# A change to a kernel

A Trainium2 kernel in raw Bass for eight cores. Each change is traced through the code before it is run; then its result is given, and at the end why.

## The inputs

From the reference program:

~~~python
kernel_name = 'mk_prb_d1_jaxref_1024_563fd7'
~~~

The reference program's inputs, by name, type and shape, before any split over the cores:

~~~text
L0_attn_x: float32 [8, 8192, 1024]
L0_attn_Wp: float32 [1024, 3072]
L0_attn_bp: float32 [3072]
L0_attn_Wu: float32 [1024, 1024]
L0_attn_bu: float32 [1024]
L0_attn_Wo: float32 [1024, 1024]
L0_attn_bo: float32 [1024]
L0_ffn_slot_init: float32 [64, 1024]
L0_ffn_w1: float32 [2048, 512]
L0_ffn_b1: float32 [512]
L0_ffn_w2: float32 [512, 64]
L0_ffn_b2: float32 [64]
L0_ffn_tau: float32 [1]
L0_ffn_Wih: float32 [3072, 1024]
L0_ffn_Whh: float32 [3072, 1024]
L0_ffn_bih: float32 [3072]
L0_ffn_bhh: float32 [3072]
L0_ffn_wq: float32 [1024, 256]
L0_ffn_bq: float32 [256]
L0_ffn_wk: float32 [1024, 256]
L0_ffn_bk: float32 [256]
L0_ffn_wv: float32 [1024, 1024]
L0_ffn_bv: float32 [1024]
L0_ffn_ln_g: float32 [1024]
L0_ffn_ln_b: float32 [1024]
L0_ffn_wvp: float32 [1024, 1024]
L0_ffn_bvp: float32 [1024]
L0_ffn_wo: float32 [1024, 1024]
L0_ffn_bo: float32 [1024]
~~~

## The kernel

This version passes the check below. Parts that the changes do not touch are left out, as marked.

~~~python
import numpy as np
import ml_dtypes
from contextlib import ExitStack
import concourse.bass as bass
import concourse.mybir as mybir
from concourse.bass_utils import run_bass_kernel_spmd
from concourse.hw_specs import get_activation_tables
def _act_set_idx(nc, funcs):
    for idx, fs in enumerate(get_activation_tables(nc.m.arch).values()):
        if all(f in fs for f in funcs):
            return idx
    raise ValueError(f"no activation table set contains {funcs}")
def _load_tab(eng, idx):
    return eng.add_instruction(mybir.InstLoadActFuncSet(
        name=eng.bass.get_next_instruction_name(),
        act_func_set_id=idx, ins=[], outs=[]))
F32 = mybir.dt.float32
BF16 = mybir.dt.bfloat16
AF = mybir.ActivationFunctionType
ALU = mybir.AluOpType
AX = mybir.AxisListType
T = 8192
TP = 512
NPH = T // TP
TPT = TP // 128
ND = 8
EPS = 1e-5
DQS = float(256 ** -0.5)
ORDER = [NPH - 2, NPH - 1] + list(range(NPH - 2))
NSPILL = NPH - 2
ROUTE = [max(12 + 6 * p, 8 * (p - 2) + 2) for p in range(NPH)]
NORM = {1: (3, 5, 6), 2: (9, 11, 12)}
# ... lines 33 to 35 left out
GH = (5, 7, 9)
NXB = 5
NYB = 5
BIAS_SEL = [((0, 6), 64), ((1, 7), 64), ((2, 8), 64), ((3, 9), 64),
# ... lines 40 to 43 left out
BIAS_ROWS = 18
CPACK = 64 + 128 + 57 + 64
BIAS_OFF = [sum(w for _, w in BIAS_SEL[:i]) for i in range(len(BIAS_SEL) + 1)]
SEMS = (
# ... lines 48 to 53 left out
    + [f"st_o{i}" for i in range(NXB)] + ["st_last"]
    + ["pe_s0T", "pe_bh", "pe_xT", "pe_h", "pe_l", "pe_slot", "pe_aT", "pe_w", "pe_k", "pe_u",
       "pe_gh", "pe_den", "pe_siT", "pe_gi", "pe_snT", "pe_qk", "pe_sc", "pe_atT", "pe_v",
       "pe_c", "pe_st", "pe_yT", "pe_svT", "pe_svw", "pe_o"]
    + ["ve_pre", "ve_s0f", "ve_smf", "ve_biash", "ve_mom", "ve_xnf", "ve_l", "ve_max8",
       "ve_alpha", "ve_b", "ve_ys", "ve_gh", "ve_den", "ve_si", "ve_sif", "ve_rz", "ve_nin",
       "ve_snew", "ve_snf", "ve_scmax", "ve_attn", "ve_atT", "ve_y", "ve_yvar", "ve_y0",
       "ve_ylnf", "ve_svT", "ve_add"]
    + ["se_tau", "se_ln", "se_rs", "se_exps", "se_hf", "se_aT", "se_g", "se_s",
       "se_rz", "se_n", "se_qk", "se_scexp", "se_v", "se_yst", "se_yrst", "se_svw"]
)
def turns(p):
    return 64 * ((p - 2) // 3 + 1)
def w_bank(g):
    return g % 4
def sync_program(sy, t, sem):
    def load_x(p):
        for h in range(2):
            if p >= 1:
                sy.wait_ge(sem["se_ln"], 4 * (p - 1) + 2 * h + 2)
            sy.dma_start(out=t.x_sl[:, h, :, :],
                         in_=t.i_x[p * TP + h * 256:p * TP + (h + 1) * 256, :]
                         .rearrange("(n p) d -> p n d", p=128)).then_inc(sem[f"ld_x{h}"], 16)
    def transpose_xn(p):
        sy.wait_ge(sem["se_ln"], 4 * p + 4)
        if p >= 3:
            sy.wait_ge(sem["pe_u"], (p - 2) * ND)
            sy.wait_ge(sem["pe_h"], (p - 2) * 4)
        for i in range(TPT):
            sy.dma_start_transpose(out=t.xn_f[:, p % 3, :, i * 128:(i + 1) * 128],
                                   in_=t.xn_tm[:, p % 3, i, :]).then_inc(sem[f"ld_xf{p % 3}"], 16)
    sy.dma_start(out=t.cpack, in_=t.i_cpack).then_inc(sem["ld_const"], 16)
    load_x(0)
    sy.wait_ge(sem["ld_wp1"], 16)
    load_x(1)
    load_x(2)
    sy.dma_start(out=t.bias_s, in_=t.i_sel).then_inc(sem["ld_rows"], 16)
    sy.dma_start(out=t.s0_h[0:64, :], in_=t.i_slot[:, 0:512]).then_inc(sem["ld_rows"], 16)
    sy.dma_start(out=t.s0_h[64:128, :], in_=t.i_slot[:, 512:1024]).then_inc(sem["ld_rows"], 16)
    for J in range(NPH * ND):
        ph, j = divmod(J, ND)
        for q in range(2, NPH):
            if NORM[q][2] == J:
                transpose_xn(q)
                if q + 1 < NPH:
                    load_x(q + 1)
        if j == ND - 1 and ph < NSPILL:
            sy.wait_ge(sem["ve_ys"], ph * ND + ND)
            sy.dma_start(out=t.d_ys[ph], in_=t.ys[:, ph % 2, :, :]).then_inc(
                sem[f"st_ys{ph % 2}"], 16)
    def load_xo(n):
        q = ORDER[n]
        for h in range(2):
            sy.dma_start(out=t.xo[n % NXB][:, 2 * h:2 * h + 2, :],
                         in_=t.i_x[q * TP + h * 256:q * TP + (h + 1) * 256, :]
                         .rearrange("(n p) d -> p n d", p=128)).then_inc(
                sem[f"ld_xo{n % NXB}"], 16)
    def load_ys(n):
        sy.dma_start(out=t.yo[n % NYB], in_=t.d_ys[ORDER[n]]).then_inc(sem[f"ld_ys{n % NYB}"], 16)
# ... lines 113 to 134 left out
def gpsimd_program(gp, t, sem):
# ... lines 136 to 141 left out
        gp.dma_start(out=t.wp[:, j], in_=t.i_wp_pk[:, j * 3072:(j + 1) * 3072]).then_inc(
            sem[f"ld_wp{j}"], 16)
    gp.wait_ge(sem["ld_wp6"], 16)
    gp.dma_start(out=t.s0_bf[0:64, :], in_=t.i_slot[:, 0:512]).then_inc(sem["ld_s0"], 16)
    gp.dma_start(out=t.s0_bf[64:128, :], in_=t.i_slot[:, 512:1024]).then_inc(sem["ld_s0"], 16)
    gp.dma_start(out=t.cw[:, 0], in_=t.i_w1s_pk.rearrange("p (k f) -> p k f", k=ND)).then_inc(
        sem["ld_w1s"], 16)
    gp.dma_start(out=t.w1t, in_=t.i_w1t_pk.rearrange("p (k f) -> p k f", k=ND)).then_inc(
        sem["ld_w1t"], 16)
    gp.dma_start(out=t.w2, in_=t.i_w2_pk.rearrange("p (k f) -> p k f", k=4)).then_inc(
        sem["ld_w2"], 16)
    gp.dma_start(out=t.bias_t[0:6, :], in_=t.i_bih.rearrange("(a b) -> a b", a=6)).then_inc(
        sem["ld_bias"], 16)
    gp.dma_start(out=t.bias_t[6:12, :], in_=t.i_bhh.rearrange("(a b) -> a b", a=6)).then_inc(
        sem["ld_bias"], 16)
    gp.dma_start(out=t.bias_t[12:14, :], in_=t.i_bv.rearrange("(a b) -> a b", a=2)).then_inc(
        sem["ld_bias"], 16)
    gp.dma_start(out=t.bias_t[14:16, :], in_=t.i_bo.rearrange("(a b) -> a b", a=2)).then_inc(
        sem["ld_bias"], 16)
    gp.dma_start(out=t.bias_t[16:18, :], in_=t.i_bof.rearrange("(a b) -> a b", a=2)).then_inc(
        sem["ld_bias"], 16)
    def jt(ap, i):
        return ap.rearrange("p (jt k f) -> p jt k f", jt=6, k=ND)[:, i]
    def pair(ap, i):
        for f in range(2):
            gp.dma_start(out=t.cw[:, f], in_=jt(ap, 2 * i + f)).then_inc(sem[f"ld_cw{f}"], 16)
# ... lines 168 to 171 left out
    gp.wait_ge(sem["ld_xf1"], turns(7))
    pair(t.i_Whh_pk, 1)
    gp.wait_ge(sem["pe_gh"], 2)
    gp.wait_ge(sem["ld_xf0"], turns(9))
    pair(t.i_Whh_pk, 2)
    gp.wait_ge(sem["pe_gh"], 3)
    gp.wait_ge(sem["ld_xf1"], turns(10))
    pair(t.i_Wih_pk, 0)
    gp.wait_ge(sem["pe_slot"], 14)
    gp.wait_ge(sem["ld_xf2"], turns(14))
    gp.dma_start(out=t.tw, in_=jt(t.i_Wih_pk, 4)).then_inc(sem["ld_tw"], 16)
    gp.wait_ge(sem["se_ln"], NPH * 4)
    gp.wait_ge(sem["ld_xf0"], turns(15))
    for i in range(2):
        gp.dma_start(out=t.xw[:, i], in_=jt(t.i_Wih_pk, 2 + i)).then_inc(sem[f"ld_xw{i}"], 16)
    gp.wait_ge(sem["pe_h"], NPH * 4)
    gp.dma_start(out=t.wqk[:, :, 0:256], in_=t.i_wq_pk.rearrange("p (k f) -> p k f", k=ND)
                 ).then_inc(sem["ld_wqk"], 16)
    gp.dma_start(out=t.wqk[:, :, 256:512], in_=t.i_wk_pk.rearrange("p (k f) -> p k f", k=ND)
                 ).then_inc(sem["ld_wqk"], 16)
    gp.wait_ge(sem["pe_u"], 14 * ND)
    gp.dma_start(out=t.xn_f[:, 1], in_=jt(t.i_Wih_pk, 5)).then_inc(sem["ld_fw"], 16)
    wv = t.i_wv_pk.rearrange("p (k f c) -> p k f c", k=ND, f=2)
    gp.wait_ge(sem["pe_slot"], 15)
    gp.dma_start(out=t.wv[0], in_=wv[:, :, 0]).then_inc(sem["ld_wv"], 16)
    gp.wait_ge(sem["pe_slot"], NPH)
    gp.dma_start(out=t.wv[1], in_=wv[:, :, 1]).then_inc(sem["ld_wv"], 16)
    gp.wait_ge(sem["pe_gi"], 3)
    gp.dma_start(out=t.wvp, in_=t.i_wvp_pk.rearrange("p (k f) -> p k f", k=ND)).then_inc(
        sem["ld_wvp"], 16)
    gp.dma_start(out=t.wo2, in_=t.i_wo2_pk.rearrange("p (k f) -> p k f", k=ND)).then_inc(
        sem["ld_wo2"], 16)
    gp.wait_ge(sem["pe_u"], 15 * ND)
    gp.dma_start(out=t.Wo, in_=t.i_Wo_pk.rearrange("p (k f) -> p k f", k=ND)).then_inc(
        sem["ld_Wo"], 16)
def tensor_program(pe, t, sem):
    W, X, S = t.bank[0:4], t.bank[5:8], t.bank[4]
    Xb = [x.bitcast(BF16) for x in X]
    def xn_transposes(p, i):
        if 4 * p + i >= 2:
            pe.wait_ge(sem["ve_xnf"], 4 * p + i - 1)
        pe.wait_ge(sem["se_ln"], 4 * p + i + 1)
        for k in range(ND):
            mm = pe.transpose(Xb[i % 2][:, k * 128:(k + 1) * 128],
                              t.xn_tm[:, p, i, k * 128:(k + 1) * 128], t.ident)
        mm.then_inc(sem["pe_xT"], 1)
    def slot_init_T():
        pe.wait_ge(sem["ld_s0"], 32)
        for c in range(4):
            mm = pe.transpose(Xb[2][:, c * 128:(c + 1) * 128], t.s0_bf[:, c * 128:(c + 1) * 128],
                              t.ident)
        mm.then_inc(sem["pe_s0T"], 1)
    def slot_mean():
        pe.wait_ge(sem["ld_w1s"], 16)
        pe.wait_ge(sem["ve_smf"], 1)
        for jh in range(4):
            for k in range(ND):
                mm = pe.matmul(X[1][:, jh:jh + 1], t.cw[:, 0, k, jh * 128:(jh + 1) * 128],
                               t.sm_fb[:, k % 4, k // 4:k // 4 + 1], start=(k == 0),
                               stop=(k == ND - 1))
        mm.then_inc(sem["pe_bh"], 1)
    def slots(p):
        pe.wait_ge(sem["ve_alpha"], p + 1)
        for i in range(TPT):
            for f in range(2):
                mm = pe.matmul(S[f * 64:(f + 1) * 64, :], t.al_bf[:, i, :],
                               t.xn_tm[:, p % 3, i, f * 512:(f + 1) * 512],
                               start=(p == 0 and i == 0), stop=(p == NPH - 1 and i == TPT - 1))
        mm.then_inc(sem["pe_slot"], 1)
        pe.wait_ge(sem["se_hf"], p * 4 + 3)
        if p in GH:
            pe.wait_ge(sem["ve_gh"], GH.index(p) + 1)
        for a in range(2):
            mm = pe.transpose(Xb[1][:, a * 128:(a + 1) * 128],
                              t.al_bf[:, 2 * a:2 * a + 2, :].rearrange("p a s -> p (a s)"),
                              t.ident)
        mm.then_inc(sem["pe_aT"], 1)
    def xn_landed(p):
        if p < 2:
            pe.wait_ge(sem["ve_xnf"], 4 * p + 4)
        else:
            pe.wait_ge(sem[f"ld_xf{p % 3}"], turns(p))
    def hidden(p, jh):
        if jh == 0:
            if p == 0:
                pe.wait_ge(sem["ld_w1t"], 16)
                pe.wait_ge(sem["ve_s0f"], 1)
            else:
                pe.wait_ge(sem["se_hf"], p * 4)
            xn_landed(p)
        elif jh == 1:
            if p >= 1:
                pe.wait_ge(sem["ve_l"], p)
        elif jh == 2:
            if p == 0:
                pe.wait_ge(sem["ve_biash"], 1)
            else:
                pe.wait_ge(sem["se_aT"], p)
        else:
            pe.wait_ge(sem["se_hf"], p * 4 + 1)
        x = (2, 0, 1, 2)[jh]
        for k in range(ND):
            mm = pe.matmul(X[x], t.w1t[:, k, jh * 128:(jh + 1) * 128], t.xn_f[:, p % 3, k, :],
                           start=(k == 0), stop=(k == ND - 1))
        mm.then_inc(sem["pe_h"], 1)
    def logits(p):
        if p == 0:
            pe.wait_ge(sem["ld_w2"], 16)
        pe.wait_ge(sem["se_hf"], p * 4 + 4)
        for i in range(TPT):
            for kh in range(4):
                mm = pe.matmul(X[0][:, i * 64:(i + 1) * 64], t.h_f[:, kh, i * 128:(i + 1) * 128],
                               t.w2[:, kh, :], start=(kh == 0), stop=(kh == 3))
        mm.then_inc(sem["pe_l"], 1)
    def gate_group(ph, j, c):
        g = ph * 24 + 3 * j + c
        if ph == 0 and c == 0:
            pe.wait_ge(sem[f"ld_wp{j}"], 16)
        if j == 0 and c == 0:
            xn_landed(ph)
        if g >= 4:
            pe.wait_ge(sem[("se_g", "se_s", "ve_b")[(g - 4) % 3]], (g - 4) // 3 + 1)
        for k in range(ND):
            mm = pe.matmul(W[w_bank(g)], t.wp[:, j].rearrange("p (c k m) -> p c k m", c=3, k=ND)[:, c, k],
                           t.xn_f[:, ph % 3, k, :], start=(k == 0), stop=(k == ND - 1))
        mm.then_inc(sem[("pe_w", "pe_k", "pe_u")[c]], 1)
    def bias(ps, which, stop=True):
        rows, w = BIAS_SEL[which]
        return pe.matmul(ps, t.bias_s[:, BIAS_OFF[which]:BIAS_OFF[which] + w], t.bias_t,
                         start=False, stop=stop)
    def slot_hidden(gate):
        pe.wait_ge(sem["se_hf"], GH[gate] * 4 + 3)
        if gate == 0:
            pe.wait_ge(sem["ld_bias"], 16 * 5)
# ... lines 306 to 316 left out
    def st_den():
        pe.wait_ge(sem["ve_den"], 1)
        pe.wait_ge(sem["ve_l"], NPH)
        pe.matmul(X[0][:, 0:1], t.pair_m, t.den, start=True, stop=True).then_inc(sem["pe_den"], 1)
    def st_si_T():
        pe.wait_ge(sem["ve_si"], 1)
        for c in range(4):
            mm = pe.transpose(Xb[1][:, c * 128:(c + 1) * 128], t.tb[:, c * 128:(c + 1) * 128], t.ident)
        mm.then_inc(sem["pe_siT"], 1)
    def st_gi(gate):
# ... lines 327 to 338 left out
        for k in range(ND):
            for f in range(2):
                mm = pe.matmul(X[gate][f * 64:(f + 1) * 64, :],
                               t.fT[:, k % 4, (k // 4) * 64:(k // 4 + 1) * 64], w[f][:, k, :],
                               start=(k == 0), stop=(k == ND - 1 and gate < 2))
        if gate == 2:
            for f in range(2):
                mm = bias(X[2][f * 64:(f + 1) * 64, :], 6 + f)
        mm.then_inc(sem["pe_gi"], 1)
    def st_snew_T():
        pe.wait_ge(sem["ve_snew"], 1)
        for c in range(4):
            mm = pe.transpose(Xb[0][:, c * 128:(c + 1) * 128], t.tb[:, c * 128:(c + 1) * 128], t.ident)
        mm.then_inc(sem["pe_snT"], 1)
    def st_qk():
        pe.wait_ge(sem["ve_snf"], 1)
        pe.wait_ge(sem["ld_wqk"], 32)
        for m in range(2):
            for dq in range(2):
                for k in range(ND):
                    mm = pe.matmul(X[1][:, m * 128 + dq * 64:m * 128 + (dq + 1) * 64],
                                   t.wqk[:, k, m * 256 + dq * 128:m * 256 + (dq + 1) * 128],
                                   t.snf[:, k % 4, (k // 4) * 64:(k // 4 + 1) * 64],
                                   start=(k == 0), stop=(k == ND - 1))
        mm.then_inc(sem["pe_qk"], 1)
    def st_scores():
        pe.wait_ge(sem["se_qk"], 1)
        for dq in range(2):
            mm = pe.matmul(X[2][0:64, 0:64], t.q_bf[:, dq, :], t.k_bf[:, dq, :],
                           start=(dq == 0), stop=(dq == 1))
        mm.then_inc(sem["pe_sc"], 1)
    def st_v():
        pe.wait_ge(sem["ld_wv"], 32)
        for k in range(ND):
            for f in range(2):
                pe.matmul(X[0][f * 64:(f + 1) * 64, :],
                          t.snf[:, k % 4, (k // 4) * 64:(k // 4 + 1) * 64],
                          t.wv[f][:, k, :], start=(k == 0), stop=False)
        for f in range(2):
            mm = bias(X[0][f * 64:(f + 1) * 64, :], 8 + f)
        mm.then_inc(sem["pe_v"], 1)
    def st_attn_T():
        pe.wait_ge(sem["ve_attn"], 1)
        pe.transpose(Xb[2][:, 0:64], t.attn[:, :, :].rearrange("p a s -> p (a s)"),
                     t.ident[0:64, 0:64]).then_inc(sem["pe_atT"], 1)
    def st_comm():
        pe.wait_ge(sem["ve_atT"], 1)
        pe.wait_ge(sem["se_v"], 1)
        pe.matmul(X[1][0:64, :], t.attnT[0:64, :], t.v_bf[0:64, :], start=True, stop=True)
        pe.matmul(X[2][64:128, :], t.attnT[64:128, :], t.v_bf[64:128, :],
                  start=True, stop=True).then_inc(sem["pe_c"], 1)
    def st_y_stats():
        pe.wait_ge(sem["se_yst"], 1)
        pe.matmul(X[0][:, 0:2], t.pair_m, t.yst, start=True, stop=True).then_inc(sem["pe_st"], 1)
    def st_y_T():
        pe.wait_ge(sem["ve_y0"], 1)
        for c in range(4):
            mm = pe.transpose(Xb[1][:, c * 128:(c + 1) * 128], t.tb[:, c * 128:(c + 1) * 128], t.ident)
        mm.then_inc(sem["pe_yT"], 1)
    def st_sv():
        pe.wait_ge(sem["ve_ylnf"], 1)
        pe.wait_ge(sem["ld_wvp"], 16)
        for f in range(ND):
            for k in range(ND):
                mm = pe.matmul(X[2][:, f * 64:(f + 1) * 64], t.wvp[:, k, f * 128:(f + 1) * 128],
                               t.fT[:, k % 4, (k // 4) * 64:(k // 4 + 1) * 64],
                               start=(k == 0), stop=(k == ND - 1))
        mm.then_inc(sem["pe_svT"], 1)
    def st_svw():
        pe.wait_ge(sem["ve_svT"], 1)
        pe.wait_ge(sem["ld_wo2"], 16)
        for k in range(ND):
            for f in range(2):
                pe.matmul(X[1 + f][f * 64:(f + 1) * 64, :], t.svT[:, k, :],
                          t.wo2[:, k, f * 512:(f + 1) * 512], start=(k == 0), stop=False)
        for f in range(2):
            mm = bias(X[1 + f][f * 64:(f + 1) * 64, :], 10 + f)
        mm.then_inc(sem["pe_svw"], 1)
    pe.wait_ge(sem["ld_const"], 16)
    for i in range(TPT):
        xn_transposes(0, i)
    for ph in range(NPH):
        for j in range(ND):
            for c in range(3):
                g, J = 3 * j + c, ph * ND + j
                gate_group(ph, j, c)
                if ph == 0 and g in (21, 22):
                    xn_transposes(1, 2 * (g - 21))
                    xn_transposes(1, 2 * (g - 21) + 1)
                if ph == 1 and g == 0:
                    slot_init_T()
                if ph == 1 and g == 6:
                    slot_mean()
                if c == 2 and J - 6 in ROUTE:
                    slots(ROUTE.index(J - 6))
                if c == 1 and J in ROUTE:
                    hidden(ROUTE.index(J), 0)
                elif c == 2 and J in ROUTE:
                    hidden(ROUTE.index(J), 1)
                elif c == 0 and J - 1 in ROUTE:
                    hidden(ROUTE.index(J - 1), 2)
                elif c == 0 and J - 2 in ROUTE:
                    hidden(ROUTE.index(J - 2), 3)
                elif c == 2 and J - 2 in ROUTE:
                    logits(ROUTE.index(J - 2))
                elif c == 0 and J - 4 in ROUTE and ROUTE.index(J - 4) in GH:
                    slot_hidden(GH.index(ROUTE.index(J - 4)))
                if ph == NPH - 2:
                    if g == 5:
                        st_den()
                    elif g == 8:
                        st_si_T()
                    elif g == 11:
                        st_gi(0)
                    elif g == 12:
                        st_gi(1)
                    elif g == 13:
                        st_gi(2)
                    elif g == 21:
# ... lines 458 to 475 left out
    def free_banks(n, i):
        if n == 0 and i == 0:
            pe.wait_ge(sem["se_s"], NPH * ND)
        if n == 0 and i == 1:
            pe.wait_ge(sem["ve_b"], NPH * ND)
        if n == 0 and i == 3:
            pe.wait_ge(sem["se_svw"], 1)
        if n >= 1:
            pe.wait_ge(sem["ve_add"], (n - 1) * TPT + i + 1)
    def ys_landed(n):
        if n == 1:
            pe.wait_ge(sem["ve_ys"], NPH * ND)
        if n >= 2:
            pe.wait_ge(sem[f"ld_ys{n % NYB}"], 16 * len(range(n % NYB if n % NYB >= 2 else n % NYB + NYB,
                                                              n + 1, NYB)))
    def out_ys(n, i, first, last):
        for k in range(ND):
            for f in range(2):
                mm = pe.matmul(t.bank[2 * i + f], t.yo[n % NYB][:, k, i * 128:(i + 1) * 128],
                               t.Wo[:, k, f * 512:(f + 1) * 512], start=(first and k == 0),
                               stop=(last and k == ND - 1))
        if last:
            mm.then_inc(sem["pe_o"], 1)
    def out_ys_halves(n, i):
        for f in range(2):
            for k in range(ND):
                mm = pe.matmul(t.bank[2 * i + f], t.yo[n % NYB][:, k, i * 128:(i + 1) * 128],
                               t.Wo[:, k, f * 512:(f + 1) * 512], start=False, stop=(k == ND - 1))
            mm.then_inc(sem["pe_o"], 1)
    def out_slots(n, a, first):
        q = ORDER[n]
        for f in range(2):
            for b in range(2):
                mm = pe.matmul(t.bank[4 * a + 2 * b + f],
                               t.alT[b * 64:(b + 1) * 64, (2 * q + a) * 128:(2 * q + a + 1) * 128],
                               t.svw[b * 64:(b + 1) * 64, f * 512:(f + 1) * 512],
                               start=first, stop=not first)
                if f == 1 and not first:
                    mm.then_inc(sem["pe_o"], 1)
    pe.wait_ge(sem["ld_Wo"], 16)
# ... lines 516 to 543 left out
def vector_program(ve, t, sem):
    W, X, S = t.bank[0:4], t.bank[5:8], t.bank[4]
    Xb = [x.bitcast(BF16) for x in X]
    def stats(q, i):
        ve.wait_ge(sem[f"ld_x{i // 2}"], 16 * (q + 1))
        for c in range(2):
            ve.bn_stats(t.bn[:, i, c, :], t.x_sl[:, i // 2, i % 2, c * 512:(c + 1) * 512])
        ve.drain()
        ve.bn_aggr(t.mv[:, i, :], t.bn[:, i, :, :].rearrange("p c s -> p (c s)"))
    def moments(q, i0, i1):
        if q >= 1:
            ve.wait_ge(sem["se_rs"], q + 1)
        ve.drain()
        ve.tensor_scalar(t.nm[:, i0:i1], t.mv[:, i0:i1, 0], -1.0, None, ALU.mult)
        ve.tensor_scalar(t.vv[:, i0:i1], t.mv[:, i0:i1, 1], EPS, None, ALU.add).then_inc(
            sem["ve_mom"], 1)
    def xn_feature(p, i):
        ve.wait_ge(sem["pe_xT"], 4 * p + i + 1)
        ve.tensor_copy(t.xn_f[:, p, :, i * 128:(i + 1) * 128],
                       Xb[i % 2].rearrange("p (k n) -> p k n", k=ND)).then_inc(sem["ve_xnf"], 1)
    def constants():
        ve.wait_ge(sem["se_tau"], 1)
        ve.wait_ge(sem["ld_const"], 16)
        ve.tensor_scalar(t.invc, t.invc, 0.1, None, ALU.add)
        ve.tensor_scalar(t.bpk2, t.bpk2, -2.0, None, ALU.mult)
        ve.tensor_scalar(t.bq_c, t.bq_c, DQS, None, ALU.mult)
        ve.drain()
        ve.reciprocal(t.invc, t.invc)
        ve.drain()
        ve.tensor_scalar(t.b2_b, t.b2_b, t.invc, None, ALU.mult).then_inc(sem["ve_pre"], 1)
    def slot_mean():
        ve.wait_ge(sem["pe_s0T"], 1)
        ve.tensor_copy(t.s0f.rearrange("p c s -> p (c s)"), Xb[2][:, 0:512]).then_inc(
            sem["ve_s0f"], 1)
        ve.drain()
        ve.reduce_sum(t.sm_f, t.s0f.rearrange("p c (h s) -> p c h s", h=2), axis=AX.X)
        ve.drain()
        ve.tensor_scalar(t.sm_fb, t.sm_f, 1.0 / 64.0, None, ALU.mult).then_inc(sem["ve_smf"], 1)
    def hidden_bias():
        ve.wait_ge(sem["pe_bh"], 1)
        ve.tensor_add(t.bias_h, X[1][:, 0:4], t.b1_c).then_inc(sem["ve_biash"], 1)
    def top8(p):
        ve.wait_ge(sem["pe_l"], p + 1)
        ve.scalar_tensor_tensor(t.l_sb, X[0][:, 0:TPT * 64].rearrange("p (i s) -> p i s", i=TPT),
                                t.invc, t.b2_b[:, None, :].to_broadcast([128, TPT, 64]),
                                ALU.mult, ALU.add).then_inc(sem["ve_l"], 1)
        ve.drain()
        for i in range(TPT):
            ve.max(out=t.m18[:, i, :], in_=t.l_sb[:, i, :])
        ve.drain()
        ve.tensor_scalar(t.m1n, t.m18[:, :, 0], -1.0, None, ALU.mult).then_inc(sem["ve_max8"], 1)
    def alpha(p):
        ve.wait_ge(sem["se_exps"], p + 1)
        if p >= 1:
            ve.wait_ge(sem["pe_aT"], p)
        for i in range(TPT):
            ve.scalar_tensor_tensor(t.e_al[:, i, :], t.l_sb[:, i, :], t.m18[:, i, 7:8],
                                    t.e_al[:, i, :], ALU.is_ge, ALU.mult)
        ve.drain()
        ve.reduce_sum(t.alns, t.e_al, axis=AX.X)
        ve.drain()
        ve.reciprocal(t.alns, t.alns)
        ve.drain()
        for i in range(TPT):
            al = ve.tensor_scalar(t.al_bf[:, i, :], t.e_al[:, i, :], t.alns[:, i:i + 1], None,
                                  ALU.mult)
        al.then_inc(sem["ve_alpha"], 1)
    def recurrence(ph, j):
        g = ph * 24 + 3 * j + 2
        ve.wait_ge(sem["se_s"], ph * ND + j + 1)
        ve.drain()
        ve.scalar_tensor_tensor(t.a_sb, t.g_sb[:, j % 2, :], -2.0, t.s2_sb[:, j % 2, :],
                                ALU.mult, ALU.mult)
        ve.wait_ge(sem["pe_u"], ph * ND + j + 1)
        ve.scalar_tensor_tensor(t.b_sb, W[w_bank(g)], t.bu_c[:, j:j + 1], t.g_sb[:, j % 2, :],
                                ALU.add, ALU.mult).then_inc(sem["ve_b"], 1)
        ve.drain()
        ve.tensor_scalar(t.a_sb, t.a_sb, 1.0, None, ALU.add)
        if j == 0 and 2 <= ph and ph - 2 < NSPILL:
            ve.wait_ge(sem[f"st_ys{ph % 2}"], 16 * (ph // 2))
        ve.drain()
        ve.tensor_tensor_scan(t.ys[:, ph % 2, j, :], t.a_sb, t.b_sb,
                              0.0 if ph == 0 else t.ys[:, (ph - 1) % 2, j, TP - 1:TP],
                              ALU.mult, ALU.add).then_inc(sem["ve_ys"], 1)
    def gh_copy(gate):
        ve.wait_ge(sem["pe_gh"], gate + 1)
        ve.tensor_copy(t.gh[:, gate, :], X[1]).then_inc(sem["ve_gh"], 1)
    def st_den():
        ve.wait_ge(sem["se_aT"], NPH)
        ve.reduce_sum(t.den, t.den_p, axis=AX.X).then_inc(sem["ve_den"], 1)
    def st_si():
        ve.wait_ge(sem["pe_den"], 1)
        ve.tensor_scalar(t.den_r, X[0][:, 0:1], 1e-8, None, ALU.add)
        ve.drain()
        ve.reciprocal(t.den_r, t.den_r)
        ve.wait_ge(sem["pe_slot"], NPH)
        ve.drain()
        ve.tensor_scalar(t.tb, S, t.den_r, None, ALU.mult).then_inc(sem["ve_si"], 1)
    def st_si_f():
        ve.wait_ge(sem["pe_siT"], 1)
        ve.tensor_copy(t.fT.rearrange("p c s -> p (c s)"), Xb[1][:, 0:512]).then_inc(
            sem["ve_sif"], 1)
    def st_rz(gate):
        ve.wait_ge(sem["pe_gi"], gate + 1)
        ve.tensor_add(t.rz[:, gate, :], X[gate], t.gh[:, gate, :]).then_inc(sem["ve_rz"], 1)
    def st_n():
        ve.wait_ge(sem["se_rz"], 1)
        ve.tensor_mul(t.rz[:, 0, :], t.rz[:, 0, :], t.gh[:, 2, :])
        ve.wait_ge(sem["pe_gi"], 3)
        ve.drain()
        ve.tensor_add(t.rz[:, 0, :], t.rz[:, 0, :], X[2]).then_inc(sem["ve_nin"], 1)
    def st_snew():
        ve.wait_ge(sem["se_n"], 1)
        ve.wait_ge(sem["ld_rows"], 16 * 3)
        ve.tensor_sub(t.snew, t.s0_h, t.n_g)
        ve.drain()
        ve.tensor_mul(t.snew, t.snew, t.rz[:, 1, :])
        ve.drain()
        ve.tensor_add(t.snew, t.snew, t.n_g)
        ve.drain()
        ve.tensor_copy(t.tb, t.snew).then_inc(sem["ve_snew"], 1)
    def st_snew_f():
        ve.wait_ge(sem["pe_snT"], 1)
        ve.tensor_copy(t.snf.rearrange("p c s -> p (c s)"), Xb[0][:, 0:512]).then_inc(
            sem["ve_snf"], 1)
    def st_max():
        ve.wait_ge(sem["pe_sc"], 1)
        ve.reduce_max(t.scm, X[2][0:64, 0:64], axis=AX.X)
        ve.drain()
        ve.tensor_scalar(t.scm, t.scm, -1.0, None, ALU.mult).then_inc(sem["ve_scmax"], 1)
    def st_attn():
        ve.wait_ge(sem["se_scexp"], 1)
        ve.reciprocal(t.scs, t.scs)
        ve.drain()
        ve.tensor_scalar(t.attn[:, 0, :], t.sc, t.scs, None, ALU.mult)
        ve.tensor_scalar(t.attn[:, 1, :], t.sc, t.scs, None, ALU.mult).then_inc(sem["ve_attn"], 1)
    def st_attn_T():
        ve.wait_ge(sem["pe_atT"], 1)
        ve.tensor_copy(t.attnT, Xb[2][:, 0:64]).then_inc(sem["ve_atT"], 1)
    def st_y():
        ve.wait_ge(sem["pe_c"], 1)
        ve.tensor_add(t.snew[0:64, :], X[1][0:64, :], t.snew[0:64, :])
        ve.tensor_add(t.snew[64:128, :], X[2][64:128, :], t.snew[64:128, :]).then_inc(
            sem["ve_y"], 1)
    def st_var():
        ve.wait_ge(sem["pe_st"], 1)
        ve.tensor_scalar(t.ymu, X[0][:, 0:1], 1.0 / 1024.0, None, ALU.mult)
        ve.tensor_scalar(t.yvar, X[0][:, 1:2], 1.0 / 1024.0, EPS, ALU.mult, ALU.add)
        ve.drain()
        ve.tensor_mul(t.ytmp, t.ymu, t.ymu)
        ve.drain()
        ve.tensor_sub(t.yvar, t.yvar, t.ytmp).then_inc(sem["ve_yvar"], 1)
    def st_y0():
        ve.wait_ge(sem["se_yrst"], 1)
        ve.scalar_tensor_tensor(t.ymu, t.ymu, -1.0, t.yrst, ALU.mult, ALU.mult)
        ve.drain()
        ve.tensor_scalar(t.tb, t.snew, t.yrst, t.ymu, ALU.mult, ALU.add).then_inc(sem["ve_y0"], 1)
    def st_y_f():
        ve.wait_ge(sem["pe_yT"], 1)
        for k in range(ND):
            c, h = k % 4, k // 4
            yl = ve.tensor_scalar(t.fT[:, c, h * 64:(h + 1) * 64],
                                  Xb[1][:, c * 128 + h * 64:c * 128 + (h + 1) * 64],
                                  t.lng_c[:, k:k + 1], t.lnb_c[:, k:k + 1], ALU.mult, ALU.add)
        yl.then_inc(sem["ve_ylnf"], 1)
    def st_sv():
        ve.wait_ge(sem["pe_svT"], 1)
        for f in range(ND):
            sv = ve.tensor_scalar(t.svT[:, f, :], X[2][:, f * 64:(f + 1) * 64],
                                  t.bvp_c[:, f:f + 1], None, ALU.add)
        sv.then_inc(sem["ve_svT"], 1)
    for h in range(2):
# ... lines 716 to 722 left out
    for ph in range(NPH):
        for j in range(ND):
            J = ph * ND + j
# ... lines 726 to 734 left out
            if J == 10:
                hidden_bias()
            if J - 2 in ROUTE:
                top8(ROUTE.index(J - 2))
            if J - 4 in ROUTE:
                alpha(ROUTE.index(J - 4))
                if ROUTE.index(J - 4) in GH:
                    gh_copy(GH.index(ROUTE.index(J - 4)))
            for q in range(1, NPH):
                if NORM[q][0] == J:
# ... lines 745 to 782 left out
    for n in range(NPH):
        for i in range(TPT):
            if i == 0:
                ve.wait_ge(sem[f"ld_xo{n % NXB}"], 32 * (n // NXB + 1))
            ve.wait_ge(sem["pe_o"], n * TPT + i + 1)
            if n == NPH - 1 and i == TPT - 1:
                break
            ve.tensor_add(t.xo[n % NXB][:, i, :], t.pair[i], t.xo[n % NXB][:, i, :]).then_inc(
                sem["ve_add"], 1)
    for f in range(2):
        ve.wait_ge(sem["pe_o"], NPH * TPT + f)
        ve.tensor_add(t.xo[n % NXB][:, i, f * 512:(f + 1) * 512], t.bank[2 * i + f],
                      t.xo[n % NXB][:, i, f * 512:(f + 1) * 512]).then_inc(sem["ve_add"], 1)
def scalar_program(se, t, sem, cfg):
    TAB_LNEXP, TAB_SIG, TAB_GELU = cfg["tab_lnexp"], cfg["tab_sig"], cfg["tab_gelu"]
    W, X, S = t.bank[0:4], t.bank[5:8], t.bank[4]
    Xb = [x.bitcast(BF16) for x in X]
    def rstd(q, i0, i1):
        se.wait_ge(sem["ve_mom"], q + 2 if q >= 1 else i1 // 2)
        if q >= 1:
            se.drain()
        se.activation(t.lv[:, i0:i1], t.vv[:, i0:i1], AF.Ln)
        se.drain()
        se.activation(t.sr[:, i0:i1], t.lv[:, i0:i1], AF.Exp, scale=-0.5)
        se.drain()
        for i in range(i0, i1):
            rs = se.activation(t.smrn[:, i:i + 1], t.nm[:, i:i + 1], AF.Identity,
                               scale=t.sr[:, i:i + 1])
        rs.then_inc(sem["se_rs"], 1)
    def normalize(q, i0, i1):
        if q >= 3:
            se.wait_ge(sem["pe_slot"], q - 2)
        se.drain()
        for i in range(i0, i1):
            se.activation(t.xn_tm[:, q % 3, i, :], t.x_sl[:, i // 2, i % 2, :], AF.Identity,
                          bias=t.smrn[:, i:i + 1], scale=t.sr[:, i:i + 1]).then_inc(
                sem["se_ln"], 1)
    def exps(p):
        se.wait_ge(sem["ve_max8"], p + 1)
        if p >= 1:
            se.wait_ge(sem["ve_alpha"], p)
        for i in range(TPT):
            ex = se.activation(t.e_al[:, i, :], t.l_sb[:, i, :], AF.Exp, bias=t.m1n[:, i:i + 1])
        ex.then_inc(sem["se_exps"], 1)
    def gelu(p):
        _load_tab(se, TAB_GELU)
        for jh, x in enumerate((2, 0, 1, 2)):
            se.wait_ge(sem["pe_h"], p * 4 + jh + 1)
            if jh == 0:
                if p == 0:
                    se.wait_ge(sem["ve_biash"], 1)
                else:
                    se.wait_ge(sem["pe_l"], p)
            se.activation(t.h_f[:, jh, :], X[x], AF.Gelu, bias=t.bias_h[:, jh:jh + 1]).then_inc(
                sem["se_hf"], 1)
        _load_tab(se, TAB_SIG)
    def alpha_T(p):
        se.wait_ge(sem["pe_aT"], p + 1)
        se.activation(t.alT[:, 2 * p * 128:(2 * p + 2) * 128], Xb[1][:, 0:256], AF.Identity,
                      accum_out=t.den_p[:, p:p + 1]).then_inc(sem["se_aT"], 1)
    def gates(ph, j):
        g = ph * 24 + 3 * j
        if g == 0:
            se.wait_ge(sem["ve_pre"], 1)
        se.wait_ge(sem["pe_w"], ph * ND + j + 1)
        if g >= 6:
            se.wait_ge(sem["ve_b"], ph * ND + j - 1)
        se.activation(t.g_sb[:, j % 2, :], W[w_bank(g)], AF.Sigmoid, bias=t.bpw[:, j:j + 1]
                      ).then_inc(sem["se_g"], 1)
        se.wait_ge(sem["pe_k"], ph * ND + j + 1)
        se.activation(t.s2_sb[:, j % 2, :], W[w_bank(g + 1)], AF.Sigmoid,
                      bias=t.bpk2[:, j:j + 1], scale=-2.0).then_inc(sem["se_s"], 1)
    def st_rz():
        se.wait_ge(sem["ve_rz"], 2)
        se.activation(t.rz[:, :, :], t.rz[:, :, :], AF.Sigmoid).then_inc(sem["se_rz"], 1)
    def st_n():
        se.wait_ge(sem["ve_nin"], 1)
        se.activation(t.n_g, t.rz[:, 0, :], AF.Tanh).then_inc(sem["se_n"], 1)
    def st_qk():
        se.wait_ge(sem["pe_qk"], 1)
        for dq in range(2):
            se.activation(t.q_bf[:, dq, :], X[1][:, dq * 64:(dq + 1) * 64], AF.Identity,
                          bias=t.bq_c[:, dq:dq + 1], scale=DQS)
            kk = se.activation(t.k_bf[:, dq, :], X[1][:, 128 + dq * 64:128 + (dq + 1) * 64],
                               AF.Identity, bias=t.bk_c[:, dq:dq + 1])
        kk.then_inc(sem["se_qk"], 1)
    def st_exp():
        se.wait_ge(sem["ve_scmax"], 1)
        _load_tab(se, TAB_LNEXP)
        se.activation(t.sc, X[2][0:64, 0:64], AF.Exp, bias=t.scm, accum_out=t.scs).then_inc(
            sem["se_scexp"], 1)
        _load_tab(se, TAB_SIG)
    def st_v():
        se.wait_ge(sem["pe_v"], 1)
        se.activation(t.v_bf, X[0], AF.Identity).then_inc(sem["se_v"], 1)
    def st_y_stats():
        se.wait_ge(sem["ve_y"], 1)
        se.activation(t.dump, t.snew, AF.Identity, accum_out=t.yst[:, 0:1])
        se.drain()
        se.activation(t.dump, t.snew, AF.Square, accum_out=t.yst[:, 1:2]).then_inc(
            sem["se_yst"], 1)
    def st_y_rstd():
        se.wait_ge(sem["ve_yvar"], 1)
        _load_tab(se, TAB_LNEXP)
        se.activation(t.ytmp, t.yvar, AF.Ln)
        se.drain()
        se.activation(t.yrst, t.ytmp, AF.Exp, scale=-0.5).then_inc(sem["se_yrst"], 1)
        _load_tab(se, TAB_SIG)
    def st_svw():
        se.wait_ge(sem["pe_svw"], 1)
        for b in range(2):
            for f in range(2):
                sw = se.activation(t.svw[b * 64:(b + 1) * 64, f * 512:(f + 1) * 512],
                                   X[1 + f][f * 64:(f + 1) * 64, :], AF.Identity)
        sw.then_inc(sem["se_svw"], 1)
    _load_tab(se, TAB_SIG)
    se.wait_ge(sem["ld_const"], 16)
    se.activation(t.invc, t.tau_b, AF.Abs).then_inc(sem["se_tau"], 1)
    _load_tab(se, TAB_LNEXP)
    for h in range(2):
        rstd(0, 2 * h, 2 * h + 2)
        normalize(0, 2 * h, 2 * h + 2)
    _load_tab(se, TAB_SIG)
    for ph in range(NPH):
        for j in range(ND):
            J = ph * ND + j
            gates(ph, j)
            if J - 6 in ROUTE:
                alpha_T(ROUTE.index(J - 6))
            if J - 1 in ROUTE:
                gelu(ROUTE.index(J - 1))
            new_exps = J - 4 in ROUTE
            new_rstd = [q for q in NORM if NORM[q][1] == J]
            if new_exps or new_rstd:
                _load_tab(se, TAB_LNEXP)
                if new_exps:
                    exps(ROUTE.index(J - 4))
                for q in new_rstd:
                    rstd(q, 0, TPT)
                _load_tab(se, TAB_SIG)
            for q in range(1, NPH):
                if NORM[q][2] == J:
                    normalize(q, 0, TPT)
            if ph == NPH - 2:
                if j == 5:
                    st_rz()
                    st_n()
            if ph == NPH - 1:
                if j == 0:
                    st_qk()
                elif j == 1:
                    st_exp()
                    st_v()
# ... lines 936 to 940 left out
    for n in range(NPH):
        for i in range(TPT):
            se.wait_ge(sem["ve_add"], n * TPT + i + 1)
            if n == NPH - 1 and i == TPT - 1:
                break
            se.dma_start(out=t.o_out[ORDER[n] * TP + i * 128:ORDER[n] * TP + (i + 1) * 128, :],
# ... lines 947 to 949 left out
        se.dma_start(out=t.o_out[ORDER[n] * TP + i * 128:ORDER[n] * TP + (i + 1) * 128,
                                 f * 512:(f + 1) * 512],
                     in_=t.xo[n % NXB][:, i, f * 512:(f + 1) * 512]).then_inc(sem["st_last"], 16)
class Tensors:
    pass
def build_nc():
    nc = bass.Bass("TRN2", target_bir_lowering=False)
    cfg = {
        "tab_lnexp": _act_set_idx(nc, {AF.Ln, AF.Exp, AF.Identity, AF.Square}),
        "tab_sig": _act_set_idx(nc, {AF.Sigmoid, AF.Tanh, AF.Identity, AF.Square, AF.Abs}),
        "tab_gelu": _act_set_idx(nc, {AF.Gelu, AF.Identity}),
    }
    t = Tensors()
    def din(name, shape, dtype=F32):
        return nc.dram_tensor(name, shape, dtype, kind="ExternalInput").ap()
# ... lines 965 to 978 left out
    t.i_wv_pk = din("wv_pk", [128, 8 * 1024])
    t.i_bv = din("bv", [1024])
    t.i_wvp_pk = din("wvp_pk", [128, 8 * 1024])
    t.i_wo2_pk = din("wo2_pk", [128, 8 * 1024])
    t.i_bof = din("bof", [1024])
    t.i_cpack = din("cpack", [128, CPACK])
    t.i_sel = din("bias_sel", [BIAS_ROWS, BIAS_OFF[-1]], BF16)
    t.o_out = nc.dram_tensor("out", [T, 1024], F32, kind="ExternalOutput").ap()
    d_ys = nc.dram_tensor("ys_out", [NSPILL, 128, ND, TP], BF16, kind="Internal").ap()
    t.d_ys = [d_ys[i] for i in range(NSPILL)]
    size = {F32: 4, BF16: 2}
    place = {"next": 16512}
    def at(name, shape, dtype, offset):
        return nc.alloc_sbuf_tensor_at("sb_" + name, shape, dtype, offset=offset)
    def region(nbytes):
        off = place["next"]
        place["next"] = off + (nbytes + 31) // 32 * 32
        return off
    def new(name, shape, dtype):
        n = size[dtype]
        for s in shape[1:]:
            n *= s
        return at(name, shape, dtype, region(n))
    r_wp = region(49152)
    r_w1t = region(8192)
    r_tm = region(24576)
    r_xr = region(16384)
    r_cw = region(16384)
    r_xf = region(24576)
    r_hf = region(4096)
    t.wp = at("wp", [128, ND, 3072], BF16, r_wp)
    t.w1t = at("w1t", [128, ND, 512], BF16, r_w1t)[:]
    t.wqk = at("wqk", [128, ND, 512], BF16, r_w1t)
    t.xn_tm = at("xn_tm", [128, 3, TPT, 1024], BF16, r_tm)
    t.tw = at("tw", [128, ND, 512], BF16, r_tm + 8192)[:]
    t.wv = [at("wv0", [128, ND, 512], BF16, r_tm + 16384)[:],
            at("wv1", [128, ND, 512], BF16, r_tm)[:]]
    t.x_sl = at("x_sl", [128, 2, 2, 1024], F32, r_xr)
    t.xw = at("xw", [128, 2, ND, 512], BF16, r_xr)
    t.wo2 = at("wo2", [128, ND, 1024], BF16, r_xr)[:]
    t.cw = at("cw", [128, 2, ND, 512], BF16, r_cw)
    t.wvp = at("wvp", [128, ND, 1024], BF16, r_cw)[:]
    t.xn_f = at("xn_f", [128, 3, ND, TP], BF16, r_xf)
    t.Wo = at("Wo", [128, ND, 1024], BF16, r_xf + 8192)[:]
    t.h_f = at("h_f", [128, 4, TP], BF16, r_hf)
    t.v_bf = at("v_bf", [128, 512], BF16, r_hf)[:]
    t.svT = at("svT", [128, ND, 64], BF16, r_hf + 1024)
    t.ys = new("ys", [128, 2, ND, TP], BF16)
    t.xo = [at("xo0", [128, TPT, 1024], F32, r_tm)[:]]
    t.xo += [at(f"xo{i + 1}", [128, TPT, 1024], F32, r_wp + 16384 * i)[:] for i in range(3)]
    t.xo += [at("xo4", [128, TPT, 1024], F32, r_xr)[:]]
    t.yo = [t.ys[:, 0], t.ys[:, 1]] + [at(f"yo{i}", [128, ND, TP], BF16, off)[:] for i, off in
                                       enumerate((r_cw, r_cw + 8192, r_tm + 16384))]
    t.g_sb = new("g_sb", [128, 2, TP], F32)
    t.s2_sb = new("s2_sb", [128, 2, TP], F32)
    t.a_sb = new("a_sb", [128, TP], F32)[:]
    t.b_sb = new("b_sb", [128, TP], F32)[:]
    r_al = region(2048)
    t.l_sb = at("l_sb", [128, TPT, 64], F32, r_al)[:]
    t.e_al = at("e_al", [128, TPT, 64], F32, r_al + 1024)[:]
    t.n_g = at("n_g", [128, 512], F32, r_al)[:]
    t.dump = at("dump", [128, 512], BF16, r_al)[:]
    t.al_bf = new("al_bf", [128, TPT, 64], BF16)[:]
    t.alT = new("alT", [128, T // 2], BF16)
    t.svw = new("svw", [128, 1024], BF16)
    t.gh = new("gh", [128, 3, 512], F32)
    t.rz = new("rz", [128, 2, 512], F32)
    t.snew = new("snew", [128, 512], F32)[:]
    t.s0_h = new("s0_h", [128, 512], F32)[:]
    t.s0f = new("s0f", [128, 4, 128], BF16)[:]
    t.tb = new("tb", [128, 512], BF16)[:]
    t.s0_bf = t.tb
    t.fT = new("fT", [128, 4, 128], BF16)[:]
    t.snf = new("snf", [128, 4, 128], BF16)[:]
    t.w2 = new("w2", [128, 4, 64], BF16)[:]
    t.bias_s = new("bias_s", [BIAS_ROWS, BIAS_OFF[-1]], BF16)[:]
    t.bias_t = new("bias_t", [BIAS_ROWS, 512], BF16)[:]
    t.q_bf = new("q_bf", [128, 2, 64], BF16)
    t.k_bf = new("k_bf", [128, 2, 64], BF16)
    t.sc = new("sc", [64, 64], F32)[:]
    t.attn = new("attn", [64, 2, 64], BF16)
    t.attnT = new("attnT", [128, 64], BF16)[:]
    t.m18 = new("m18", [128, TPT, 8], F32)[:]
    t.den_p = new("den_p", [128, NPH], F32)[:]
    cols = new("cols", [128, 448], F32)
    t.cpack = cols[:, 0:CPACK]
    used = [0]
    def col(name, n, p=128):
        used[0] += n
        return cols[0:p, used[0] - n:used[0]]
    t.ident = col("ident", 64).bitcast(BF16)
    t.pair_m = col("pair_m", 128)
    t.bpw = col("bpw", 8)
    t.bpk2 = col("bpk2", 8)
# ... lines 1073 to 1089 left out
    t.mv = col("mv", TPT * 2).rearrange("p (i s) -> p i s", i=TPT)
    t.alns = col("alns", TPT)
    t.sr = col("sr", TPT)
    t.smrn = col("smrn", TPT)
# ... lines 1094 to 1102 left out
    t.sm_f = col("sm_f", 8).rearrange("p (c h) -> p c h", c=4)
    t.sm_fb = new("sm_fb", [128, 4, 2], BF16)[:]
    assert place["next"] <= 229344, place["next"]
    with ExitStack() as ctx:
        ps = [ctx.enter_context(nc.psum_tensor(f"ps{i}", [128, 1024], F32)) for i in range(4)]
        t.pair = [p[:, :] for p in ps]
        t.bank = [ps[b // 2][:, (b % 2) * 512:(b % 2 + 1) * 512] for b in range(8)]
        sem = {name: ctx.enter_context(nc.semaphore(name)) for name in SEMS}
        with nc.Block() as block:
            @block.sync
            def _(eng):
                sync_program(eng, t, sem)
            @block.gpsimd
            def _(eng):
                gpsimd_program(eng, t, sem)
            @block.tensor
            def _(eng):
                tensor_program(eng, t, sem)
            @block.vector
            def _(eng):
                vector_program(eng, t, sem)
            @block.scalar
            def _(eng):
                scalar_program(eng, t, sem, cfg)
    return nc
def make_in_maps(inputs, n_cores=8):
    x = np.ascontiguousarray(np.asarray(inputs["L0_attn_x"], dtype=np.float32))
    def f32(v):
        return np.ascontiguousarray(np.asarray(inputs[v], np.float32))
    def pk(a, k):
        return np.ascontiguousarray(
            a.reshape(k, 128, -1).transpose(1, 0, 2).reshape(128, -1))
    def cpk(a, k):
        return np.ascontiguousarray(a.reshape(k, 128).T)
    def jtpk(a):
        return np.ascontiguousarray(
            a.reshape(8, 128, 6, 512).transpose(1, 2, 0, 3).reshape(128, -1))
# ... lines 1140 to 1148 left out
    words = [np.eye(128, dtype=ml_dtypes.bfloat16).view(np.float32),
             np.tile(np.eye(64, dtype=np.float32), (2, 2)),
# ... lines 1151 to 1177 left out
def kernel(**inputs):
    nc = build_nc()
    res = run_bass_kernel_spmd(nc, make_in_maps(inputs), core_ids=list(range(8)))
    out = np.stack([r["out"] for r in res.results], axis=0)
    return out.astype(np.float32)
~~~

## The check

Each version is built for the chip and then run in the instruction-level simulator with its race detector on. The run must end, and the outputs must be finite and agree with the reference within bounds. A version can fail by a data race, a semaphore race, a deadlock, NaN or inf, wrong values, a read of memory that it has not written, or a refusal by the build. The simulator fills memory that was never written with NaN and refuses most reads of bytes that still belong to an earlier tile.

## Change 1, to the kernel above

~~~diff
--- before.py
+++ after.py
@@ -81,7 +81,7 @@
             sy.wait_ge(sem["pe_h"], (p - 2) * 4)
         for i in range(TPT):
             sy.dma_start_transpose(out=t.xn_f[:, p % 3, :, i * 128:(i + 1) * 128],
-                                   in_=t.xn_tm[:, p % 3, i, :]).then_inc(sem[f"ld_xf{p % 3}"], 16)
+                                   in_=t.xn_tm[:, p % 4, i, :]).then_inc(sem[f"ld_xf{p % 3}"], 16)
     sy.dma_start(out=t.cpack, in_=t.i_cpack).then_inc(sem["ld_const"], 16)
     load_x(0)
     sy.wait_ge(sem["ld_wp1"], 16)
@@ -194,7 +194,7 @@
     wv = t.i_wv_pk.rearrange("p (k f c) -> p k f c", k=ND, f=2)
     gp.wait_ge(sem["pe_slot"], 15)
     gp.dma_start(out=t.wv[0], in_=wv[:, :, 0]).then_inc(sem["ld_wv"], 16)
-    gp.wait_ge(sem["pe_slot"], NPH)
+    gp.wait_ge(sem["pe_slot"], 13)
     gp.dma_start(out=t.wv[1], in_=wv[:, :, 1]).then_inc(sem["ld_wv"], 16)
     gp.wait_ge(sem["pe_gi"], 3)
     gp.dma_start(out=t.wvp, in_=t.i_wvp_pk.rearrange("p (k f) -> p k f", k=ND)).then_inc(
@@ -232,20 +232,22 @@
         mm.then_inc(sem["pe_bh"], 1)
     def slots(p):
         pe.wait_ge(sem["ve_alpha"], p + 1)
-        for i in range(TPT):
-            for f in range(2):
-                mm = pe.matmul(S[f * 64:(f + 1) * 64, :], t.al_bf[:, i, :],
-                               t.xn_tm[:, p % 3, i, f * 512:(f + 1) * 512],
-                               start=(p == 0 and i == 0), stop=(p == NPH - 1 and i == TPT - 1))
-        mm.then_inc(sem["pe_slot"], 1)
+        for r in (p - 1, p):
+            for i in range(TPT):
+                for f in range(2):
+                    mm = pe.matmul(S[f * 64:(f + 1) * 64, :], t.al_bf[:, r % 2, i, :],
+                                   t.xn_tm[:, r % 4, i, f * 512:(f + 1) * 512],
+                                   start=(r == 0 and i == 0), stop=(r == NPH - 1 and i == TPT - 1))
+            mm.then_inc(sem["pe_slot"], 1)
         pe.wait_ge(sem["se_hf"], p * 4 + 3)
         if p in GH:
             pe.wait_ge(sem["ve_gh"], GH.index(p) + 1)
-        for a in range(2):
-            mm = pe.transpose(Xb[1][:, a * 128:(a + 1) * 128],
-                              t.al_bf[:, 2 * a:2 * a + 2, :].rearrange("p a s -> p (a s)"),
-                              t.ident)
-        mm.then_inc(sem["pe_aT"], 1)
+        for r in (p - 1, p):
+            for a in range(2):
+                mm = pe.transpose(Xb[1][:, (2 * (r % 2) + a) * 128:(2 * (r % 2) + a + 1) * 128],
+                                  t.al_bf[:, r % 2, 2 * a:2 * a + 2, :].rearrange("p a s -> p (a s)"),
+                                  t.ident)
+            mm.then_inc(sem["pe_aT"], 1)
     def xn_landed(p):
         if p < 2:
             pe.wait_ge(sem["ve_xnf"], 4 * p + 4)
@@ -265,8 +267,10 @@
         elif jh == 2:
             if p == 0:
                 pe.wait_ge(sem["ve_biash"], 1)
+            elif p >= 2:
+                pe.wait_ge(sem["se_aT"], p // 2 * 2)
             else:
-                pe.wait_ge(sem["se_aT"], p)
+                pe.wait_ge(sem["se_hf"], 3)
         else:
             pe.wait_ge(sem["se_hf"], p * 4 + 1)
         x = (2, 0, 1, 2)[jh]
@@ -429,7 +433,7 @@
                     slot_init_T()
                 if ph == 1 and g == 6:
                     slot_mean()
-                if c == 2 and J - 6 in ROUTE:
+                if c == 2 and J - 6 in ROUTE and ROUTE.index(J - 6) % 2 == 1:
                     slots(ROUTE.index(J - 6))
                 if c == 1 and J in ROUTE:
                     hidden(ROUTE.index(J), 0)
@@ -594,8 +598,8 @@
         ve.tensor_scalar(t.m1n, t.m18[:, :, 0], -1.0, None, ALU.mult).then_inc(sem["ve_max8"], 1)
     def alpha(p):
         ve.wait_ge(sem["se_exps"], p + 1)
-        if p >= 1:
-            ve.wait_ge(sem["pe_aT"], p)
+        if p >= 2:
+            ve.wait_ge(sem["pe_aT"], p - 1)
         for i in range(TPT):
             ve.scalar_tensor_tensor(t.e_al[:, i, :], t.l_sb[:, i, :], t.m18[:, i, 7:8],
                                     t.e_al[:, i, :], ALU.is_ge, ALU.mult)
@@ -605,7 +609,7 @@
         ve.reciprocal(t.alns, t.alns)
         ve.drain()
         for i in range(TPT):
-            al = ve.tensor_scalar(t.al_bf[:, i, :], t.e_al[:, i, :], t.alns[:, i:i + 1], None,
+            al = ve.tensor_scalar(t.al_bf[:, p % 2, i, :], t.e_al[:, i, :], t.alns[:, i:i + 1], None,
                                   ALU.mult)
         al.then_inc(sem["ve_alpha"], 1)
     def recurrence(ph, j):
@@ -810,11 +814,11 @@
                                scale=t.sr[:, i:i + 1])
         rs.then_inc(sem["se_rs"], 1)
     def normalize(q, i0, i1):
-        if q >= 3:
-            se.wait_ge(sem["pe_slot"], q - 2)
+        if q >= 4:
+            se.wait_ge(sem["pe_slot"], q - 3)
         se.drain()
         for i in range(i0, i1):
-            se.activation(t.xn_tm[:, q % 3, i, :], t.x_sl[:, i // 2, i % 2, :], AF.Identity,
+            se.activation(t.xn_tm[:, q % 4, i, :], t.x_sl[:, i // 2, i % 2, :], AF.Identity,
                           bias=t.smrn[:, i:i + 1], scale=t.sr[:, i:i + 1]).then_inc(
                 sem["se_ln"], 1)
     def exps(p):
@@ -838,7 +842,8 @@
         _load_tab(se, TAB_SIG)
     def alpha_T(p):
         se.wait_ge(sem["pe_aT"], p + 1)
-        se.activation(t.alT[:, 2 * p * 128:(2 * p + 2) * 128], Xb[1][:, 0:256], AF.Identity,
+        se.activation(t.alT[:, 2 * p * 128:(2 * p + 2) * 128],
+                      Xb[1][:, p % 2 * 256:(p % 2 + 1) * 256], AF.Identity,
                       accum_out=t.den_p[:, p:p + 1]).then_inc(sem["se_aT"], 1)
     def gates(ph, j):
         g = ph * 24 + 3 * j
@@ -907,7 +912,8 @@
         for j in range(ND):
             J = ph * ND + j
             gates(ph, j)
-            if J - 6 in ROUTE:
+            if J - 6 in ROUTE and ROUTE.index(J - 6) % 2 == 1:
+                alpha_T(ROUTE.index(J - 6) - 1)
                 alpha_T(ROUTE.index(J - 6))
             if J - 1 in ROUTE:
                 gelu(ROUTE.index(J - 1))
@@ -1001,7 +1007,7 @@
         return at(name, shape, dtype, region(n))
     r_wp = region(49152)
     r_w1t = region(8192)
-    r_tm = region(24576)
+    r_tm = region(32768)
     r_xr = region(16384)
     r_cw = region(16384)
     r_xf = region(24576)
@@ -1009,7 +1015,7 @@
     t.wp = at("wp", [128, ND, 3072], BF16, r_wp)
     t.w1t = at("w1t", [128, ND, 512], BF16, r_w1t)[:]
     t.wqk = at("wqk", [128, ND, 512], BF16, r_w1t)
-    t.xn_tm = at("xn_tm", [128, 3, TPT, 1024], BF16, r_tm)
+    t.xn_tm = at("xn_tm", [128, 4, TPT, 1024], BF16, r_tm)
     t.tw = at("tw", [128, ND, 512], BF16, r_tm + 8192)[:]
     t.wv = [at("wv0", [128, ND, 512], BF16, r_tm + 16384)[:],
             at("wv1", [128, ND, 512], BF16, r_tm)[:]]
@@ -1038,13 +1044,14 @@
     t.e_al = at("e_al", [128, TPT, 64], F32, r_al + 1024)[:]
     t.n_g = at("n_g", [128, 512], F32, r_al)[:]
     t.dump = at("dump", [128, 512], BF16, r_al)[:]
-    t.al_bf = new("al_bf", [128, TPT, 64], BF16)[:]
+    t.al_bf = new("al_bf", [128, 2, TPT, 64], BF16)
     t.alT = new("alT", [128, T // 2], BF16)
-    t.svw = new("svw", [128, 1024], BF16)
+    r_sw = region(2048)
+    t.s0_h = at("s0_h", [128, 512], F32, r_sw)[:]
+    t.svw = at("svw", [128, 1024], BF16, r_sw)
     t.gh = new("gh", [128, 3, 512], F32)
-    t.rz = new("rz", [128, 2, 512], F32)
+    t.rz = at("rz", [128, 2, 512], F32, r_hf)
     t.snew = new("snew", [128, 512], F32)[:]
-    t.s0_h = new("s0_h", [128, 512], F32)[:]
     t.s0f = new("s0f", [128, 4, 128], BF16)[:]
     t.tb = new("tb", [128, 512], BF16)[:]
     t.s0_bf = t.tb
~~~

### Trace

1. The hunks in order.
- `transpose_xn`: source slot `p % 4` of `xn_tm`.
- gpsimd: the wait before `wv[1]` changes from `pe_slot` NPH to 13.
- `slots`: loops `r in (p - 1, p)`, reads `al_bf[:, r % 2]` and `xn_tm[:, r % 4]`, accumulates in S, and transposes into `Xb[1]` columns 0:512. `pe_slot` and `pe_aT` rise once per r.
- `hidden` jh 2: waits `se_aT` for `p // 2 * 2`, or `se_hf` 3 at p = 1.
- PE loop: `slots` runs for odd p only.
- `alpha`: waits `pe_aT` p - 1 and writes `al_bf[:, p % 2]`.
- `normalize`: slot `q % 4`, wait `pe_slot` q - 3.
- `alpha_T`: reads half `p % 2` of the columns; the ACT loop calls it for p - 1 and p.
- Memory: `r_tm` 32768, `xn_tm` four slots, `al_bf` two slots, `svw` and `s0_h` share `r_sw`, `rz` moves onto `r_hf`.

2. Schedule. ROUTE is 12, 18, 24, ..., 90 (p = 13), 98, 106. `slots(1)` falls at J = 24, `slots(3)` at 36, `slots(13)` at 96, `slots(15)` at 112. The counts run 2, 4, ..., 14, 16, so the final `pe_slot` and `pe_aT` are still 16.

3. Can `normalize` overwrite a live `xn_tm` slot? q = 4 reuses slot 0 and waits `pe_slot` 1, raised after the r = 0 matmuls. q = 15 reuses slot 3 and waits 12, that is r = 11. The DMA transpose of the old slot is also finished: `hidden(r)` waited on `ld_xf` through `xn_landed` earlier in the PE stream.
For lateness, q = 4 needs J = 24, as the old `slots(1)` did; q = 6 needs 36, q = 14 needs 84, the old positions. Odd q values become ready earlier: q = 5 at 24 instead of 30. No new cycle comes from here.

4. Aliases of `r_tm`. The last users are 12 in slot 0, 13 in slot 1, 14 in slot 2, 15 in slot 3. `tw` sits in slot 1 and waits `pe_slot` 14, so r = 13 is done. `wv[0]` sits in slot 2 and waits 15, so r = 14 is done. `wv[1]` sits in slot 0; its need is r = 12, and 13 is enough, already implied by the 15 before it. The lowered wait is therefore consistent with four slots. The left-out sync lines hold the `xo`/`yo` waits; those buffers keep their offsets over the same weights.

5. `al_bf`. `alpha(2)` rewrites slot 0 and waits `pe_aT` 1, which follows the r = 0 matmuls and transposes in PE order. `alpha(3)` waits 2; `alpha(14)` waits 13, given by `slots(13)` at J = 96, before its J = 102. `slots(1)` waits `ve_alpha` 2, which covers alpha 0 and 1. Both slots are filled before they are read. For S, `start` holds only at r = 0, i = 0, with the two f halves in different quadrants, so accumulation is unchanged.

6. `hidden(p, 2)` overwriting X[1]. p = 2 waits `se_aT` 2, raised by ACT at J = 24, before PE's J = 25. p = 3 waits 2 as well, and its jh 0 already waited `se_hf` 12, so `gelu(2)` has read X[1]. p = 14 waits 14, given at J = 96. p = 1 has `se_hf` 4 from jh 0. The gate copies use `ve_gh`, and GH = 5, 7, 9 are all odd, so each is still waited on in `slots`. These handovers are ordered.

7. Inside `slots`, what separates the second pair of transposes from the first read? PE runs the r = 0 transposes into `Xb[1]` columns 0:256, then `mm.then_inc(sem["pe_aT"], 1)` inside the r loop, then at once the r = 1 transposes into columns 256:512. ACT's `alpha_T(0)` waits `sem["pe_aT"], p + 1`, which is 1, and reads columns 0:256.
The bytes are disjoint: 0 to 511 against 512 to 1023. But X[1] is one 2 KiB bank, and both accesses span all 128 partitions. The Trainium skill's PSUM page says that a TensorE write and a ScalarE read of one bank and quadrant at once collide even at disjoint columns, and that the hardware does not arbitrate.

8. Does some other wait close this? No wait stands between the two r passes of the second loop; the `se_hf` and `ve_gh` waits precede both. ACT at J = 24 has finished `gates`, whose inputs are `pe_w` and `pe_k`, earlier than PE's c = 2 group and `slots`, so ACT can already be parked on `pe_aT`. The increment to 1 then releases ACT while the r = 1 transposes are due. The same holds at every odd p, up to 15. In the old code one `pe_aT` increment followed both transposes of its bank and the next writer waited for `se_aT`, so that overlap did not exist.

9. Remaining aliases. `rz` on `h_f`: DVE writes it after `pe_gi`, later in PE order than `logits(15)` at J = 108. `v_bf` and `svT` cover the first 2048 bytes, `rz[0]`; they are written after `pe_v` and `pe_svT`, which follow snew and thus `se_n`. `rz[1]` is outside them. `svw` over `s0_h`: the write follows `pe_svw`, long after `st_snew` read `s0_h`. Both are ordered.

10. Space. The seven large regions add to 151552. From `ys` to `b_sb` the sum reaches 180224; `r_al`, `al_bf`, `alT`, `r_sw`, `gh`, `snew` give 201728; `s0f`, `tb`, `fT`, `snf`, `w2` give 206336. Twelve bias selectors of width 64 would make `bias_s` 1536 bytes (part of that list is left out), giving 207872. `bias_t` to `den_p` give 210240, `cols` and `sm_fb` 212064. With 16512 this is 228576, under 229344. The four-dimensional `al_bf` handle is sliced to three dimensions before `rearrange`, and the transposes still write bf16 into a bf16 view.

11. Weighing. Slots, counts, aliases and space hold together. The one unordered pair is the r = odd transpose against the r = even `alpha_T` read, in bank X[1], likely on every pair and first met at J = 24. The remaining doubt is whether the detector reports a bank overlap with disjoint columns. The forecast is a PSUM bank conflict.

Verdict before the run: it fails with a data race (chance of passing: 30 in 100).

### Result

The version failed with a data race.

~~~text
PsumBankConflict: PSUM bank conflict (core 0): Activation READ(ps3) and the earlier PE WRITE(ps3) both use PSUM bank 6, partitions 0-31, and nothing orders them: the earlier instruction is PE instruction #824 and engine Activation is only synchronized with PE instructions through #822.
Prior Instruction I-1383 :  PE Matmult out=[dt.bfloat16@ps3_set+384:[[2048, 128], [1, 128]]] in=[dt.bfloat16@sb_cols_98_set:[[896, 128], [1, 128]], dt.bfloat16@sb_al_bf_77_set+384:[[512, 128], [1, 128]]] start_tensor_calc=True stop_tensor_calc=True is_transpose=True tile_size=(128, 128) tile_position=(0, 0)  update:S[pe_aT]++1
Current Instruction I-9037 : ACT Activation out=[dt.bfloat16@sb_alT_78_set:[[4096, 128], [1, 256]], dt.float32@sb_den_p_97_set:[[16, 128], [1, 1]]] in=[dt.bfloat16@ps3_set:[[2048, 128], [1, 256]], 0, 1, 0] func=ActivationFunctionType.Identity  update:S[se_aT]++1
~~~

## Trying a fix

Step 7 found this fault. PE #824 is the r = 1, a = 1 transpose (`+384`); Activation, synchronized through #822 by `pe_aT` 1, reads bank 6 in `alpha_T(0)`. `alpha_T` must wait for both passes of its pair, which keeps the paired `slots` intact.

~~~diff
--- before.py
+++ after.py
@@ -842,5 +842,5 @@
         _load_tab(se, TAB_SIG)
     def alpha_T(p):
-        se.wait_ge(sem["pe_aT"], p + 1)
+        se.wait_ge(sem["pe_aT"], p // 2 * 2 + 2)
         se.activation(t.alT[:, 2 * p * 128:(2 * p + 2) * 128],
                       Xb[1][:, p % 2 * 256:(p % 2 + 1) * 256], AF.Identity,
~~~

Both `alpha_T` calls of a pair now wait for `pe_aT` 2, 4, ..., 16, so all four transposes precede either read. `slots` never waits for `se_aT` between its passes, so no cycle forms. The next write to X[1], in `hidden` of the next even p, waits for both reads. No count or space total changes. A second fault behind left-out lines is the main risk, and the traced aliases make it small. Chance of passing: 88 in 100.

The patched version passed the check.

The run confirms that waiting for both passes clears the conflict; the patched version was not run on a chip. The patch cures the fault and gives up only the overlap of the even `alpha_T` with the odd transposes. The forecast's "The next write to X[1], in `hidden` of the next even p" is false after `slots(15)`: there `st_si_T` writes next, held through `ve_den`, whose producer waits `se_aT` NPH.

## Why change 1 failed

The rule is PSUM bank ownership: by the PSUM page of the Trainium skill, a TensorE write and a ScalarE read of one bank and quadrant must not overlap in time, disjoint columns included.

In the kernel before the change the bank held one r, its single `pe_aT` increment followed both transposes, and `hidden` jh 2 waited `se_aT` before rewriting X[1].

A chip could be harmed too, where the read and the write overlap in time: the page gives `PSUM_COLLISION`, status 1004, and mostly wrong data for colliding readers.

The trace in hindsight. The forecast before the first run was right. Steps 7 and 8 decided it.

One slip, in step 3: "`hidden(r)` waited on `ld_xf` through `xn_landed`" is untrue for r = 0 and r = 1, which q = 4 and q = 5 reuse. There `xn_landed` waits `ve_xnf` at `4 * p + 4`, and PE rather than a DMA did those transposes; the order still holds.

The result settles step 11's doubt: disjoint columns in one bank are reported. Step 10 guessed twelve selectors of width 64 for the left-out `BIAS_SEL` lines, and step 4 left the `xo` and `yo` waits to left-out lines. The patched version passed, so no second fault showed.

To carry over. When a change packs two producer passes into one PSUM bank and signals each pass separately, check each read against every write to the same bank and quadrant, not merely to the columns it reads: either the reader waits for the later write, as in the patch, or the later write waits for the reader.
